# A change to a kernel

A Trainium2 kernel in raw Bass. Each change is traced through the code before it is run; then its result is given, and at the end why.

## The inputs

The reference program's inputs, by name, type and shape:

~~~text
x: float32 [6250, 256]
src: int32 [100000]
dst: int32 [100000]
edge_weight: float32 [100000]
L0_mix_W_qk: float32 [2, 256, 256]
L0_mix_b_qk: float32 [2, 256]
L0_mix_W_v: float32 [256, 256]
L0_mix_b_v: float32 [256]
L0_mix_gamma: float32 [256]
L0_mix_beta: float32 [256]
L0_ffn_gamma: float32 [256]
L0_ffn_beta: float32 [256]
L0_ffn_Wr: float32 [256, 8]
L0_ffn_br: float32 [8]
L0_ffn_W1: float32 [8, 256, 512]
L0_ffn_b1: float32 [8, 512]
L0_ffn_W2: float32 [8, 512, 256]
L0_ffn_b2: float32 [8, 256]
~~~

## The kernel

This version passes the check below. Parts that the changes do not touch are left out, as marked.

~~~python
from contextlib import ExitStack
import concourse.bass as bass
from concourse import mybir
F32 = mybir.dt.float32
BF16 = mybir.dt.bfloat16
I32 = mybir.dt.int32
U32 = mybir.dt.uint32
ALU = mybir.AluOpType
ACT = mybir.ActivationFunctionType
AX_X = mybir.AxisListType.X
P = 128
PI = 3.141592653589793
MAGIC = 12582912.0
TURN_HI = 6.28125
TURN_MID = 0.0019350051879882812
TURN_LO = 2.0 * PI - TURN_HI - TURN_MID
def gnn_layer(nc, x, src, dst, edge_weight, W_qk, b_qk, W_v, b_v, bn_gamma, bn_beta,
              gamma, beta, Wr, br, W1, b1, W2, b2, out):
    N, D = x.shape
    NE = src.shape[0]
    NX, _, H = W1.shape
    KB = D // P
    NT = (N + P - 1) // P
    FULL = N // P
    TAIL = N - FULL * P
# ... lines 26 to 31 stand in the diff
    CAP = P - 1
    G = 4
    NOROW = 512.0
    LEVELS = 6
    NEWT = 2 * LEVELS
# ... lines 37 to 50 left out
    assert EP * EL == NE and EL % BL == 0 and TAIL and D == 2 * P and H % P == 0 and MT <= P and 4 <= EARLY < LEAST and 3 * (EARLY - 1) >= NT - 1
    ctx = ExitStack()
    with ctx:
# ... lines 54 to 59 left out
        incl_d = dram("incl_d", [NB, BL])
        incl_out = incl_d.rearrange("(p c) l -> p (c l)", p=EP)
        ends_d = dram("ends_d", [EP, NB // EP])
        rec_d = dram("rec_d", [NE, REC])
        send_d = dram("send_d", [2 * HALF, DM])
        first_d = dram("first_d", [N, D])
        R1 = sb("R1", [P, NT * DM])
# ... lines 67 to 91 left out
        i_f, j_f, g_i, g_j, cnt, incl, theta, turn = [prep(EL, parts=EP) for _ in range(8)]
        i_raw, j_raw = incl.bitcast(I32), cnt.bitcast(I32)
        rec = prep(EL, REC, parts=EP)
# ... lines 95 to 102 left out
        rows = chunk(G, BL)
# ... lines 104 to 118 left out
        LmI = chunk(G, P)
        Yt = chunk(G, P)
# ... lines 121 to 135 left out
        addhi = Pacc.rearrange("p k d -> p (k d)")[:, DC:DC + DC // 2].bitcast(BF16)
        turned0 = soft(KB, D)
        late = Carve(R4)
        xt = [late(4, D) for _ in range(2)]
        squares = late(4, D)
        PT, lam = [squares[:, 2 * i:2 * i + 2, :] for i in range(2)]
        moe = Carve(R2)
        b2B = moe(NX, D)
        w1c = [moe(KB, H) for _ in range(2)]
        xm = [moe(DM) for _ in range(2)]
        xmT = [moe(D) for _ in range(2)]
        hT = [moe(H // P, P) for _ in range(2)]
# ... lines 148 to 200 left out
        poff = sb("poff", [P, 1])
# ... lines 202 to 242 left out
        o1 = [bank[h][:, 0:2 * P].rearrange("p (c n) -> p c n", c=2) for h in range(2)]
        o2 = [bank[2 + h][:, 0:2 * P].rearrange("p (c n) -> p c n", c=2) for h in range(2)]
        gb = [bank[5 + h].rearrange("p (c n) -> p c n", c=2) for h in range(2)]
        TB, apV, misc = bank[4], bank[5], bank[7]
        apM = [bank[6][:, 0:D], bank[5][:, D:2 * D]]
        S = {}
        for n in ("const consts tables edges keys_loaded wload xld0a xld0b xld1 xld2 xld3 xld4 xld5 xld_tail sines cnt_ready poff_ready counts_own dve act pool pe recs_out ends_in "
                  "xn_ready xT_psum xT_done keys_psum ebias_ready exp_done exT_psum exT_done "
                  "mix_psum mix_acc LT_psum o1_psum W_done o2_psum Y_done Jt_own V_psum V_done M_psum M_done "
                  "blk_seen rows_in pos_seen recs_in sought_next found_own flds_own flds_ready taken Ot_ready scaled_rows TB_psum marks_ready Lready B_own B_ready GT_psum GT_done Rt_ready ST_ready Y_ready D_psum D_done "
                  "incl_out ends_out rec_out rstd_ready stats_own setup_dve ngroups combT_ok comb_pe comb_dve parts_own setup_own wrg_ok x2_psum x2_done "
                  "std_need squared std_done scl_ready z_ready msk_ready rank_psum slot_ready "
                  "w_loaded bias_loaded ends_ready pads0 pads1 zeros_out entry_ready entry_psum tiles_ready top_sent next_sent gates_ok xt0 xt1 xm0 xm1 dest_ready back_own "
                  "xmT_psum xmT_done w1_own b1_loaded h_psum hT_done y_psum y_done ysc0 ysc1 "
                  "first0 first1 mixed u_done v_own t_done wexp_need wexp_done x_own r_own t_own "
                  "scan_ok angles_ok xstats_ok pn_ok pT_ok lamstats_ok bn_ok hits_own M_ready comb_moved addrow_ok addparts_ok parts_made dve_settled pool_settled idx_set empty_group swap_ready swapped").split():
# ... lines 259 to 264 left out
            def link(ins):
                n[0] += 1
                ins.then_inc(s, 1)
                eng.wait_ge(s, n[0])
            link.n = n
            return link
        def at_least(eng, s, v):
            if not isinstance(v, int) or v > 0:
# ... lines 273 to 278 stand in the diff
        a_tgt, a_oth, a_cs, a_co, a_lim, a_single = [ahead_fld[:, i, :] for i in range(6)]
        posA, posB = pos[:, 0, :], pos[:, 1, :]
        c_t, c_o, c_cs, c_co, c_last = [cur[:, i, :] for i in range(5)]
# ... lines 282 to 284 left out
        def reach(lv):
            return 2 << lv
# ... lines 287 to 298 left out
        def _(sp):
# ... lines 300 to 302 left out
            for half, part in enumerate("ab"):
                sp.dma_start(x_all[:, 4 * half:4 * half + 4, :], xg_src[:, 4 * half:4 * half + 4, :]).then_inc(S["xld0" + part], 16)
# ... lines 305 to 310 left out
            for dstt, s in ((wq, W_qk[0]), (wv, W_v)):
                sp.dma_start(dstt, s.rearrange("(k p) e -> p k e", p=P)).then_inc(S["wload"], 16)
            sp.dma_start(wr_s[:, :, :], Wr.rearrange("(k p) e -> p k e", p=P)).then_inc(S["wload"], 16)
            for dstt, s in ((bq_c, b_qk[0]), (bng_c, bn_gamma), (bnb_c, bn_beta), (gam_c, gamma), (bet_c, beta)):
                with nc.allow_non_contiguous_dma(reason="one column of a small vector"):
                    sp.dma_start(dstt[:, :], s.rearrange("(k p) -> p k", p=P)).then_inc(S["wload"], 16)
            for dstt, s, n in ((bvB, b_v, D), (brB, br, NX)):
                sp.dma_start(dstt[:, :], bcast_row(s, n)).then_inc(S["wload"], 16)
            with nc.allow_non_contiguous_dma(reason="one column of a small vector"):
# ... lines 320 to 334 stand in the diff
            for e in range(NX):
                if e:
                    sp.wait_ge(S["w_loaded"], 32 * e)
# ... lines 338 to 383 left out
        def _(pool):
            link = chain(pool, S["pool"])
            TSp, TTp = nc.gpsimd.tensor_scalar, nc.gpsimd.tensor_tensor
# ... lines 387 to 423 left out
            link(nc.gpsimd.tensor_scalar(sought[:, :], sought[:, :], 0.5, None, ALU.add))
            link(nc.gpsimd.tensor_scalar(minsub[:, :], prow[:, :], float(P - 1), None, ALU.is_ge))
            link(nc.gpsimd.tensor_scalar(maxsub[:, :], prow[:, :], 1.0, None, ALU.is_ge))
# ... lines 427 to 432 stand in the diff
            link(TSp(g_i, i_f, float(D), None, ALU.is_ge))
            link(TSp(g_j, j_f, float(D), None, ALU.is_ge))
            link(TTp(incl, g_i, g_j, ALU.add))
            TSp(cnt, incl, -1.0, 2.0, ALU.mult, ALU.add).then_inc(S["cnt_ready"], 1)
            link(TSp(rec[:, :, 0], i_f, float(D - 1), None, ALU.min))
            link(TSp(rec[:, :, 2], j_f, float(D - 1), None, ALU.min))
            link(nc.gpsimd.tensor_copy(rec[:, :, 6], g_i))
            link(TTp(rec[:, :, 1], rec[:, :, 2], rec[:, :, 0], ALU.subtract))
            link(TTp(g_j, i_f, j_f, ALU.subtract))
            link(TSp(rec[:, :, 7], g_j, 0.0, None, ALU.is_equal))
# ... lines 443 to 454 stand in the diff
            link(TSp(turn, theta, 0.0, None, ALU.max))
            link(TSp(part_turn, theta, 0.0, None, ALU.min))
            link(TTp(turn, turn, part_turn, ALU.subtract))
            link(TSp(turn, turn, -1.0, PI / 2, ALU.mult, ALU.add))
# ... lines 459 to 463 left out
            def gather_blocks(k):
                pool.wait_ge(S["blk_seen"], k + 1)
                settle(pool)
                nc.gpsimd.tensor_copy(sought_in[:, :], sought[:, :])
                found_by(k, 1, TSp(found[:, 0, :], seen[:, 0, :], 0.5, NB / 2.0, ALU.mult, ALU.add))
                found_by(k, 2, TSp(found[:, 1, :], found[:, 0, :], float(NB - 1), None, ALU.min))
                nc.gpsimd.tensor_copy(idx[:, 0, :], found[:, 1, :]).then_inc(S["idx_set"], 1)
                pool.wait_ge(S["idx_set"], k * 2 + 1)
                settle(pool)
                TSp(sought[:, :], sought[:, :], float(CAP * G), None, ALU.add).then_inc(S["sought_next"], 1)
                for g in range(G):
                    nc.gpsimd.indirect_dma_start(
                        out=rows[:, g, :], out_offset=None, in_=incl_d,
                        in_offset=bass.IndirectOffsetOnAxis(ap=idx[:, 0, g:g + 1], axis=0)).then_inc(S["rows_in"], 16)
            def gather_steps(k):
                pool.wait_ge(S["pos_seen"], k + 1)
                at_least(pool, S["flds_own"], k * PERF)
                settle(pool)
                TSp(found[:, 0, :], found[:, 1, :], float(BL), BL / 2.0, ALU.mult, ALU.add)
                found_by(k, 3, TSp(found[:, 2, :], seen[:, 1, :], 0.5, None, ALU.mult))
                found_by(k, 4, nc.gpsimd.tensor_tensor(found[:, 2, :], found[:, 2, :], found[:, 0, :], ALU.add))
                TSp(idx[:, 1, :], found[:, 2, :], float(NE - 1), None, ALU.min).then_inc(S["idx_set"], 1)
                pool.wait_ge(S["idx_set"], k * 2 + 2)
                settle(pool)
                for g in range(G):
                    nc.gpsimd.indirect_dma_start(
                        out=recs[:, g, :], out_offset=None, in_=rec_d,
                        in_offset=bass.IndirectOffsetOnAxis(ap=idx[:, 1, g:g + 1], axis=0)).then_inc(S["recs_in"], 16)
            def fields(k):
                def level(i, last):
                    last.then_inc(S["flds_own"], 1)
                    pool.wait_ge(S["flds_own"], k * PERF + i)
                    settle(pool)
                r_i, r_d, r_j, r_c, r_s, r_n, r_g, r_e = [recs[:, :, i] for i in range(REC)]
                pool.wait_ge(S["recs_in"], k * (16 * G) + 16 * G)
                at_least(pool, S["taken"], k)
                at_least(pool, S["TB_psum"], k)
                settle(pool)
                level(1, TTp(sub, slotnum[:, :], r_n, ALU.subtract))
                TSp(v1, sub, minsub[:, :], None, ALU.is_ge)
                TSp(v2, sub, maxsub[:, :], None, ALU.is_le)
                TSp(v3, slotnum[:, :], total[:, :], None, ALU.is_lt)
                TSp(a_lim, sub, -1.0, prow[:, :], ALU.mult, ALU.add)
                level(2, TTp(isj, sub, r_g, ALU.add))
                TTp(v1, v1, v2, ALU.mult)
                TSp(sg, isj, 2.0, -1.0, ALU.mult, ALU.add)
                TTp(twin, isj, r_e, ALU.mult)
                level(3, TTp(dj, isj, r_d, ALU.mult))
                TTp(v1, v1, v3, ALU.mult)
                TTp(a_oth, r_j, dj, ALU.subtract)
                TTp(sg, r_s, sg, ALU.mult)
                TTp(twin, twin, r_e, ALU.subtract)
                level(4, TTp(a_tgt, dj, r_i, ALU.add))
                TSp(a_single, twin, 1.0, None, ALU.add)
                TTp(a_cs, r_c, v1, ALU.mult)
                TTp(a_co, sg, v1, ALU.mult)
                level(5, TSp(a_tgt, a_tgt, -NOROW, None, ALU.add))
                level(6, TTp(a_tgt, a_tgt, v1, ALU.mult))
                TSp(slotnum[:, :], slotnum[:, :], float(CAP * G), None, ALU.add)
# ... lines 523 to 535 stand in the diff
            nc.gpsimd.memset(keep[:, :, :], 1.0)
            nc.gpsimd.tensor_copy(col0b, col0[:, :])
            nc.gpsimd.tensor_scalar(ident2, ident[:, :], 2.0, None, ALU.mult)
# ... lines 539 to 547 stand in the diff
                fields(k + 2)
                gather_steps(k + 3)
                gather_blocks(k + 4)
            pool.wait_ge(S["recs_in"], n * (16 * G) + 3 * 16 * G)
# ... lines 552 to 556 left out
            for i in range(3):
                part = addparts[32 * i:32 * i + 1, :]
                pl(nc.gpsimd.tensor_copy(addhi, addrow))
                pl(nc.gpsimd.tensor_copy(part, addhi[32 * i:32 * i + 1, :]))
                if i < 2:
                    pl(TTp(addrow, addrow, addhi, ALU.subtract))
# ... lines 563 to 573 left out
            def send_back(i, b, into):
                pool.wait_ge(S["y_done"], i + 3)
                settle(pool)
                nc.gpsimd.indirect_dma_start(
                    out=into, out_offset=bass.IndirectOffsetOnAxis(ap=dest_now[b][:, :], axis=0),
                    in_=yb[b], in_offset=None, bounds_check=N - 1, oob_is_err=False).then_inc(S[f"ysc{b}"], 16)
            def fetch_first(i, b, n):
                pool.wait_ge(S["dest_ready"], i + 1)
                at_least(pool, S["mixed"], n)
# ... lines 583 to 615 left out
            pairs = pool.value_load(pairs_i[0:1, 1:2], min_val=2 * LEAST, max_val=MT // 2)
            for b in range(2):
                pool.wait_ge(S[f"ysc{b}"], pairs * 16)
                settle(pool)
# ... lines 620 to 628 stand in the diff
                t0, t1 = BATCH[i]
                nc.scalar.activation(stdv[:, t0:t1], mv[:, t0:t1, 1], ACT.Sqrt, bias=eps).then_inc(S["act"], 1)
            def norm_rows(q, b, W=GRP):
                nt, r = (W + P - 1) // P, W % P or P
                at_least(act, S["mix_psum"], q - 2)
# ... lines 634 to 638 left out
            def search(k, gs):
                at_least(act, S["sought_next"], k)
                for g in gs:
                    last = nc.scalar.activation(junk[:, g, :], ends, ACT.Sign, bias=sought[:, g:g + 1], scale=-1.0,
                                                accum_out=seen[:, 0, g:g + 1])
                if gs[-1] == G - 1:
                    last.then_inc(S["blk_seen"], 1)
            def search_in(k, gs):
                act.wait_ge(S["rows_in"], k * (16 * G) + 16 * G)
                for g in gs:
                    last = nc.scalar.activation(rows[:, g, :], rows[:, g, :], ACT.Sign, bias=sought_in[:, g:g + 1], scale=-1.0,
                                                accum_out=seen[:, 1, g:g + 1])
                if gs[-1] == G - 1:
                    last.then_inc(S["pos_seen"], 1)
            def turned_in(q, W=GRP):
                act.wait_ge(S["xT_psum"], q + 1)
                for kb in range(KB):
                    last = nc.scalar.activation(xnT[:, kb, bass.ds(q * GRP, W)], bank[kb][:, 0:W], ACT.Copy)
                last.then_inc(S["xT_done"], 1)
            def exps(q, W=GRP):
                act.wait_ge(S["ebias_ready"], q + 1)
                at_least(act, S["exT_psum"], q)
# ... lines 661 to 665 left out
            def mix_step(q, b):
                norm_rows(q + 2, (b + 2) % 3, TAIL if isinstance(q, int) and q + 2 == NG12 else GRP)
                turned_in(q + 2, TAIL if isinstance(q, int) and q + 2 == NG12 else GRP)
# ... lines 669 to 677 left out
            mix_step(0, 0)
            exps(1)
            mix_step(1, 1)
# ... lines 681 to 683 left out
            mix_step(2, 2)
            exps(3)
            mix_step(3, 0)
# ... lines 687 to 689 left out
            search(0, range(G))
            act.wait_ge(S["rstd_ready"], 4)
            for q in range(4, NG12 - 1):
                mix_step(q, q % 3)
                exps(q + 1)
                if q == 4:
                    act.wait_ge(S["angles_ok"], 1)
# ... lines 697 to 712 stand in the diff
                act.wait_ge(S["V_psum"], k * G + (g + 1))
                nc.scalar.activation(Vs[:, :], apV[:, 0:D], ACT.Copy).then_inc(S["V_done"], 1)
            def moved_GT(k):
                for h in range(2):
                    act.wait_ge(S["GT_psum"], k * 2 + (h + 1))
                    nc.scalar.activation(GT[:, 2 * h:2 * h + 2, :], gb[h], ACT.Copy).then_inc(S["GT_done"], 1)
            def better(k, lv):
                into = Yt if lv < LEVELS - 1 else Jt
                d = reach(lv)
                if lv == LEVELS - 1:
                    act.wait_ge(S["Jt_own"], k + 1)
                for hf in range(2):
                    act.wait_ge(S["o2_psum"], k * NEWT + (2 * lv + hf + 1))
                    nc.scalar.activation(into[0:P - d, 2 * hf:2 * hf + 2, d:P], o2[hf][0:P - d, :, d:P], ACT.Copy).then_inc(S["Y_done"], 1)
            def inverse_so_far(k):
                act.wait_ge(S["Y_done"], k * NEWT + (2 * LEVELS))
                nc.scalar.activation(Jt[:, :, :], Yt[:, :, :], ACT.Copy).then_inc(S["Jt_own"], 1)
            def scaled(k, which, gs):
                act.wait_ge(S["Ot_ready" if which else "Rt_ready"], k + 1)
                if which == 0:
# ... lines 733 to 735 left out
                into, ones_, by = ((Bmat, Rt, c_cs), (Both, Ot, c_co))[which]
                for g in gs:
                    last = nc.scalar.activation(into[:, g, :], ones_[:, g, :], ACT.Copy, scale=by[:, g:g + 1])
                last.then_inc(S["scaled_rows"], 1)
            def last_writes(k):
                act.wait_ge(S["Rt_ready"], k + 1)
                act.wait_ge(S["M_psum"], k * (2 * G) + 2 * G)
                for g in range(G):
                    last = nc.scalar.activation(STm[:, g, :], Rt[:, g, :], ACT.Copy, scale=c_last[:, g:g + 1])
                last.then_inc(S["ST_ready"], 1)
            act.sem_inc(S["Y_done"], 2)
            act.wait_ge(S["empty_group"], 1)
            act.sem_inc(S["ST_ready"], 1)
            with loop(act, 0, n) as k:
                moved_GT(k)
                search(k + 4, (0, 1))
                better(k, 0)
                apply_v(k, 0)
                search(k + 4, (2, 3))
                scaled(k, 0, (0, 1))
                better(k, 1)
                search_in(k + 3, (0, 1))
# ... lines 758 to 760 left out
                search_in(k + 3, (2, 3))
# ... lines 762 to 778 left out
            nc.scalar.activation(comb[:, :, 0:D], bank[0].rearrange("p (a b) -> p a b", a=KB), ACT.Copy).then_inc(S["comb_moved"], 1)
            def norms(q, nt=4, r=P):
# ... lines 781 to 783 left out
                for t in range(at, at + nt):
                    last = nc.scalar.activation(squares[0:r, t - at, :], row_all[0:r, t, 0:D], ACT.Square, bias=row_all[0:r, t, MEAN:MEAN + 1], scale=-1.0,
# ... lines 786 to 812 left out
            def moe_gelu(i, b):
                e = act.value_load(ttab[0:1, 0, bass.ds(i, 1)], min_val=0, max_val=NX - 1)
                at_least(act, S["y_psum"], i)
# ... lines 816 to 838 left out
        def _(dve):
# ... lines 840 to 856 left out
            def scales(i):
                dve.wait_ge(S["act"], i + 1)
                t0, t1 = BATCH[i]
                own(nc.vector.reciprocal(rstd[:, t0:t1], stdv[:, t0:t1]))
                STT(nmr[:, t0:t1], mv[:, t0:t1, 0], -1.0, rstd[:, t0:t1], ALU.mult, ALU.mult).then_inc(S["rstd_ready"], 1)
            row_stats("xld0a", 0, 4).then_inc(S["xstats_ok"], 1)
            scales(0)
            row_stats("xld0b", 4, 8)
            row_stats("xld1", 8, 16).then_inc(S["xstats_ok"], 1)
            scales(1)
# ... lines 867 to 871 left out
            def maxima(q, W=GRP):
# ... lines 873 to 878 left out
                at_least(dve, S["exp_done"], q)
                TT(new_m[:, :], run_m[:, :], grp_m[:, :], ALU.max).then_inc(S["dve"], 1)
                dve.wait_ge(S["dve"], n0 + 2)
                TT(dm[:, :], run_m[:, :], new_m[:, :], ALU.subtract)
                TT(ebias[:, :], bk_c[:, :], new_m[:, :], ALU.subtract).then_inc(S["dve"], 1)
                dve.wait_ge(S["dve"], n0 + 3)
                nc.vector.tensor_copy(run_m[:, :], new_m[:, :])
                TT(ebias[:, :], ebias[:, :], bk_c[:, :], ALU.subtract).then_inc(S["ebias_ready"], 1)
# ... lines 887 to 898 left out
            def weighted_sum(q):
                dve.wait_ge(S["mix_psum"], q + 1)
# ... lines 901 to 903 left out
                last.then_inc(S["mix_acc"], 1)
            def mix_step(q, b):
                const = isinstance(q, int)
                if not const or q > 0:
                    weighted_sum(q - 1)
                turned_exps(q, TAIL if const and q == NG12 else GRP)
                if not const or q + 1 <= NG12:
                    maxima(q + 1, TAIL if const and q + 1 == NG12 else GRP)
            dve.wait_ge(S["keys_loaded"], 32)
            maxima(0)
# ... lines 914 to 929 stand in the diff
            scales(3)
            def mix_steps(lo, hi):
                with loop(dve, lo, hi) as k:
                    for b in range(3):
                        mix_step(k * 3 + (b + 1), (b + 1) % 3)
# ... lines 935 to 947 left out
            def take_fields(k):
                dve.wait_ge(S["flds_ready"], k + 1)
                nc.vector.tensor_copy(fld[:, 0:6, :].rearrange("p a g -> p (a g)"), ahead_fld.rearrange("p a g -> p (a g)"))\
                    .then_inc(S["taken"], 1)
                dve.wait_ge(S["taken"], k + 1)
# ... lines 953 to 972 left out
                dve.wait_ge(S["marks_ready"], k + 1)
            def other_part(k):
                for g in range(G):
                    last = STT(othpart[:, g, :], seenat[:, G + g, :], co[:, g:g + 1], ident[:, :], ALU.mult, ALU.subtract)
                done(k, 4, last)
            def build_L(k):
                for g in range(G):
                    last = STT(LmI[:, g, :], seenat[:, g, :], cs[:, g:g + 1], othpart[:, g, :], ALU.mult, ALU.add)
                last.then_inc(S["Lready"], 1)
            def find_last(k):
                dve.wait_ge(S["D_psum"], k + 1)
                STT(lastw, misc[:, G * KB:G * KB + G], 0.0, single, ALU.is_equal, ALU.mult).then_inc(S["swap_ready"], 1)
            def first_guess(k):
                dve.wait_ge(S["LT_psum"], k + 1)
                at_least(dve, S["Jt_own"], k)
                TT(Yt[:, :, :], TB[:, :].rearrange("p (g n) -> p g n", g=G),
                   ident2.rearrange("p (a n) -> p a n", a=1).broadcast_to([P, G, P]), ALU.add).then_inc(S["Y_ready"], 1)
            def swap(k):
                dve.wait_ge(S["swap_ready"], k + 1)
                dve.wait_ge(S["ST_ready"], k + 1)
                for dst_, s_ in ((c_t, tgt), (c_o, oth), (c_cs, csb), (c_co, cob), (c_last, lastw)):
# ... lines 994 to 996 left out
            def factor(k, lv):
                for hf in range(2):
                    dve.wait_ge(S["o1_psum"], k * NEWT + (2 * lv + hf + 1))
                    w = P - reach(lv)
                    TT(Wc[:, 2 * hf:2 * hf + 2, 0:w], o1[hf][:, :, 0:w], over_tiles(ident2[:, 0:w], 2),
                       ALU.add).then_inc(S["W_done"], 1)
# ... lines 1003 to 1010 left out
            def rows_read(k):
                dve.wait_ge(S["scaled_rows"], k * 4 + 4)
                TT(Bmat[:, :, :], Bmat[:, :, :], Both[:, :, :], ALU.add).then_inc(S["B_ready"], 1)
            def apply_m(k, g):
                for kb in range(KB):
                    dve.wait_ge(S["M_psum"], k * (2 * G) + (2 * g + kb + 1))
                    last = STT(Mrot[:, kb, :], Mrot[:, kb, :], keep[:, g, kb:kb + 1], apM[kb], ALU.mult, ALU.add)
                last.then_inc(S["M_done"], 1)
            def kept(k):
                dve.wait_ge(S["M_done"], k * G + (G + 1))
# ... lines 1021 to 1032 stand in the diff
            find_latest(0)
            mark_latest(0)
            mix_step(NG12, NG12 % 3)
            other_part(0)
            build_L(0)
            weighted_sum(NG12)
            dve.wait_ge(S["M_ready"], 1)
            dve.wait_ge(S["mix_acc"], NG12 + 1)
            dve.sem_inc(S["M_done"], 1)
# ... lines 1042 to 1045 left out
            with loop(dve, 0, n) as k:
                k1 = k + 1
                swap(k)
                take_fields(k1)
                slot_masks(k1)
# ... lines 1051 to 1053 left out
                find_hits(k1, (0, 1))
                factor(k, 1)
                apply_m(k, 0)
                find_hits(k1, (2, 3))
                factor(k, 2)
                find_latest(k1)
                apply_m(k, 1)
                factor(k, 3)
                mark_latest(k1)
# ... lines 1063 to 1072 stand in the diff
            link = chain(dve, S["setup_dve"])
            dve.wait_ge(S["wload"], 16 * 10)
            for kb in range(KB):
                last = TS(wrg[:, kb, :], wr_s[:, kb, :], gam_c[:, kb:kb + 1], None, ALU.mult)
            last.then_inc(S["wrg_ok"], 1)
            link(nc.vector.reciprocal(rsum[:, :], ssum[:, :]))
            dve.wait_ge(S["mix_acc"], NG12 + 1)
# ... lines 1080 to 1108 left out
            for kb in range(KB):
                last = TS(lam[:, kb, :], lam[:, kb, :], mvl[:, kb, 0:1], small[:, 8 + kb:9 + kb], ALU.subtract, ALU.mult)
# ... lines 1111 to 1133 left out
            dve.wait_ge(S["M_done"], n * G + (G + 1))
# ... lines 1135 to 1176 left out
            def choose(q, nt=4, r=P):
# ... lines 1178 to 1186 left out
                TT(topd[0:r, first_tile(q):first_tile(q) + nt], top[0:r, 0:nt, 1], top[0:r, 0:nt, 0], ALU.subtract)
# ... lines 1188 to 1213 left out
            tl(TT(upto[:, :], base18[:, :], start18[:, :], ALU.subtract))
# ... lines 1215 to 1220 left out
            tl(STT(ntile[:, :, NX], pairs12[:, :], 2.0, tiles12[:, :], ALU.mult, ALU.subtract))
# ... lines 1222 to 1247 left out
            def numbers_back(i, b, k):
                dve.wait_ge(S["dest_ready"], i + 1)
                at_least(dve, S[f"ysc{b}"], k * 16)
# ... lines 1251 to 1256 left out
            def expert_columns(i, b):
                e = expert_of(i)
                at_least(dve, S["h_psum"], (i - 1) * 2)
# ... lines 1260 to 1319 left out
        def _(pe):
            link = chain(pe, S["pe"])
            mm, tr = nc.tensor.matmul, nc.tensor.transpose
# ... lines 1323 to 1330 left out
            def keys(q, W=GRP):
                pe.wait_ge(S["xT_done"], q + 1)
                at_least(pe, S["exp_done"], q)
                for db in range(KB):
                    for kb in range(KB):
                        last = mm(bank[2 + db][:, 0:W], wk[:, kb, db * P:(db + 1) * P],
# ... lines 1337 to 1345 left out
            def weigh(q, b, W=GRP):
                nt, r = (W + P - 1) // P, W % P or P
                pe.wait_ge(S["exT_done"], q + 1)
                at_least(pe, S["mix_acc"], q)
                for kb in range(KB):
                    for t in range(nt):
                        last = mm(bank[6][:, kb * D:(kb + 1) * D], exT[0:r, t, kb * P:(kb + 1) * P], xng[b][0:r, t, :],
                                  start=(t == 0), stop=(t == nt - 1))
                last.then_inc(S["mix_psum"], 1)
            def mix_step(q, b):
                const = isinstance(q, int)
                turn_exps(q, TAIL if const and q == NG12 else GRP)
                if not const or q + 1 <= NG12:
                    keys(q + 1, TAIL if const and q + 1 == NG12 else GRP)
                if not const or q + 2 <= NG12:
                    turn_in(q + 2, (b + 2) % 3, TAIL if const and q + 2 == NG12 else GRP)
                weigh(q, b, TAIL if const and q == NG12 else GRP)
            turn_in(0, 0)
            pe.wait_ge(S["keys_loaded"], 32)
            keys(0)
# ... lines 1366 to 1375 stand in the diff
                    for b in range(3):
                        mix_step(k * 3 + (b + 1), (b + 1) % 3)
            mix_steps(1, (NG12 - 3) // 3)
            def spread_targets(k):
                pe.wait_ge(S["flds_ready"], k + 1)
                for g in range(G):
                    last = mm(spread_into(k)[:, g * P:(g + 1) * P], tb16[:, g:g + 1].broadcast_to([P, P]), identb[:, :],
                              start=True, stop=True)
                last.then_inc(S["TB_psum"], 1)
            def apply_v(k, g):
                pe.wait_ge(S["M_done"], k * G + (g + 1))
                pe.wait_ge(S["GT_done"], k * 2 + (g // 2 + 1))
                for kb in range(KB):
                    last = mm(apV[:, 0:D], GT[:, g, kb * P:(kb + 1) * P], Mrot[:, kb, :], start=(kb == 0), stop=(kb == KB - 1))
                last.then_inc(S["V_psum"], 1)
            def apply_m(k, g):
                pe.wait_ge(S["V_done"], k * G + (g + 1))
# ... lines 1393 to 1395 left out
                for rb in range(KB):
                    mm(apM[rb], STm[:, g, rb * P:(rb + 1) * P], Vs[:, :], start=True, stop=True).then_inc(S["M_psum"], 1)
            def turn_L(k):
                pe.wait_ge(S["Lready"], k + 1)
                for g in range(G):
                    last = tr(TB[:, g * P:(g + 1) * P], LmI[:, g, :], ident[:, :])
                last.then_inc(S["LT_psum"], 1)
            def count_later(k):
                pe.wait_ge(S["marks_ready"], k + 1)
                for g in range(G):
                    last = mm(misc[:, G * KB + g:G * KB + g + 1], seenat[:, g, :], onesb[:, 0:1], start=True, stop=True)
                last.then_inc(S["D_psum"], 1)
            def count_writes(k):
                pe.wait_ge(S["Rt_ready"], k + 1)
                for g in range(G):
                    for kb in range(KB):
                        mm(misc[:, g * KB + kb:g * KB + kb + 1], Rt[:, g, kb * P:(kb + 1) * P], last16[:, g:g + 1],
                           start=True, stop=True)
            def transform(k):
                pe.wait_ge(S["M_done"], k * G + 1)
                pe.wait_ge(S["B_ready"], k + 1)
                for g in range(G):
                    if g % 2 == 0:
                        pe.wait_ge(S["Y_done"], k * NEWT + (g // 2 + 1))
                    for kb in range(KB):
                        last = mm(gb[g // 2][:, g % 2, kb * P:(kb + 1) * P], Bmat[:, g, kb * P:(kb + 1) * P], Jt[:, g, :],
# ... lines 1422 to 1424 left out
            def residual(k, lv):
                for hf in range(2):
                    if lv == 0:
                        pe.wait_ge(S["Y_ready"], k + 1)
                    else:
                        pe.wait_ge(S["Y_done"], k * NEWT + (2 * lv + hf + 1))
                    w = P - reach(lv)
                    for g in (2 * hf, 2 * hf + 1):
                        last = mm(o1[hf][:, g % 2, 0:w], Yt[:, g, :], LmI[:, g, 0:w], start=True, stop=True)
                    last.then_inc(S["o1_psum"], 1)
            def better(k, lv):
                for hf in range(2):
                    pe.wait_ge(S["W_done"], k * NEWT + (2 * lv + hf + 1))
                    if lv == 0:
                        pe.wait_ge(S["Y_done"], k * NEWT + (hf + 1))
                    d = reach(lv)
# ... lines 1441 to 1448 stand in the diff
            count_later(0)
            n = pe.value_load(n_groups_i[0:1, 0:1], min_val=1, max_val=4 * NE)
            with loop(pe, 0, n) as k:
                transform(k)
                residual(k, 0)
                spread_targets(k + 1)
# ... lines 1455 to 1468 left out
                apply_v(k, 3)
                better(k, 4)
                apply_m(k, 3)
# ... lines 1472 to 1479 stand in the diff
            for src_, bk in ((Pacc, 0), (wq, 1)):
                for a in range(KB):
                    for b in range(KB):
# ... lines 1483 to 1485 left out
            def values(db):
                for kb in range(KB):
                    last = mm(bank[2][:, db * D:(db + 1) * D], PT[:, kb, db * P:(db + 1) * P], wv[:, kb, :],
# ... lines 1489 to 1496 left out
            for kb in range(KB):
                mm(bank[3][:, 0:NX], ones[:, :], wrg[:, kb, :], start=(kb == 0), stop=(kb == KB - 1))
            for kb in range(KB):
                mm(bank[3][:, NX:2 * NX], bet_c[:, kb:kb + 1].broadcast_to([P, P]), wr_s[:, kb, :], start=(kb == 0), stop=(kb == KB - 1))
# ... lines 1501 to 1504 left out
            for rb in range(KB):
                for kb in range(KB):
                    mm(bank[3][:, 2 * NX + rb:2 * NX + rb + 1], bn[:, kb, rb * P:(rb + 1) * P], bq_c[:, kb:kb + 1],
                       start=(kb == 0), stop=(kb == KB - 1))
            for kb in range(KB):
                last = mm(bank[2][:, 0:D], bq_c[:, kb:kb + 1].broadcast_to([P, P]), bn[:, kb, :],
# ... lines 1511 to 1513 left out
            for ib in range(KB):
                for kb in range(KB):
                    last = mm(bank[0][:, ib * D:(ib + 1) * D], wqT[:, kb, ib * P:(ib + 1) * P], bn[:, kb, :],
# ... lines 1517 to 1519 left out
            for a in range(KB):
                last = mm(bank[7][:, 0:NX], add_c[:, a:a + 1].broadcast_to([P, P]), comb[:, a, D + NX:AVG],
# ... lines 1522 to 1524 left out
            for rb in range(KB):
                for kb in range(KB):
                    last = mm(bank[1][:, rb * D:(rb + 1) * D], bn[:, kb, rb * P:(rb + 1) * P], wqT[:, kb, :],
                              start=(kb == 0), stop=(kb == KB - 1))
            last.then_inc(S["pe"], 1)
            pe.wait_ge(S["M_done"], n * G + (G + 1))
# ... lines 1531 to 1535 left out
            for ib in range(KB):
                for a in range(KB):
                    last = mm(bank[6][:, ib * NX:(ib + 1) * NX], turned0[:, a, ib * P:(ib + 1) * P], comb[:, a, D + NX:AVG],
# ... lines 1539 to 1542 left out
            def sum_pe(q, h):
# ... lines 1544 to 1547 left out
                for t in range(2 * h, min(2 * h + 2, nt)):
                    into = sums[j % 3][0:r, t % 2, :]
                    mm(into, onesb[0:96, 0:r], addparts[:, :], start=True, stop=False)
                    for kb in range(KB):
                        at = (first_tile(q) + t) * P
                        last = mm(into, xnT[:, kb, at:at + r], comb[:, kb, :], start=False, stop=(kb == KB - 1))
                last.then_inc(S["x2_psum"], 1)
            def rank_pe(q):
                pe.wait_ge(S["msk_ready"], q + 1)
                mm(bank[6][:, 0:5 * 2 * NR], trib[:, :], ohb[:, :, :].rearrange("p t e -> p (t e)"), start=True, stop=False)
                for t in range(4):
                    last = mm(bank[6][:, (t + 1) * 2 * NR:5 * 2 * NR].rearrange("p (t e) -> p t e", e=2 * NR), onesb[:, :],
# ... lines 1560 to 1578 left out
            def turn_x(i, b, uses):
                pe.wait_ge(S[f"xm{b}"], uses * 16 + 16)
                at_least(pe, S["xmT_done"], i - 1)
# ... lines 1582 to 1584 left out
            def first_product(i, b):
                pe.wait_ge(S["xmT_done"], i + 1)
                pe.wait_ge(S["w1_own"], i + 1)
                at_least(pe, S["hT_done"], i)
                for c in range(H // P):
                    for kb in range(KB):
                        last = mm(bank[2 + 2 * b + c // 2][:, (c % 2) * P:(c % 2 + 1) * P], w1c[b][:, kb, c * P:(c + 1) * P],
# ... lines 1592 to 1594 left out
            def second_product(i, b):
# ... lines 1596 to 1598 left out
                for c in range(H // P):
                    last = mm(bank[6 + b][:, 0:D], hT[b][:, c, :],
# ... lines 1601 to 1620 left out
_INS = ["x", "src", "dst", "edge_weight", "L0_mix_W_qk", "L0_mix_b_qk", "L0_mix_W_v", "L0_mix_b_v", "L0_mix_gamma",
# ... lines 1622 to 1638 left out
~~~

## The check

Each version is built for the chip and then run in the instruction-level simulator with its race detector on. The run must end, and the outputs must be finite and agree with the reference within bounds. A version can fail by a data race, a semaphore race, a deadlock, NaN or inf, wrong values, a read of memory that it has not written, or a refusal by the build. The simulator fills memory that was never written with NaN and refuses most reads of bytes that still belong to an earlier tile.

## Change 1, to the kernel above

~~~diff
--- before.py
+++ after.py
@@ -26,6 +26,7 @@
     EPS = 1e-5
     EP = 125
     EL = NE // EP
+    EVEN = EP - EP % 16
     BL = 200
     NB = NE // BL
     REC = 8
@@ -273,6 +274,8 @@
                 eng.wait_ge(s, v)
         def settle(eng):
             eng.sem_inc(S["dve_settled"] if eng is nc.vector else S["pool_settled"], 1)
+        def parts_of(v):
+            return v[0:EVEN], v[EVEN:EP]
         def bcast_row(ap, n):
             return ap.rearrange("(a n) -> a n", a=1).broadcast_to([P, n])
         tgt, oth, cs, co, lim, single, csb, cob, lastw, sub, v1, v2, v3, isj, sg, twin, dj = [fld[:, i, :] for i in range(17)]
@@ -320,15 +323,18 @@
                 sp.dma_start(b1c[:, :, :].rearrange("p e c -> p (e c)"), b1.rearrange("e (c p) -> p (e c)", p=P)).then_inc(S["b1_loaded"], 16)
             sp.wait_ge(S["recs_out"], 1)
             with nc.allow_non_contiguous_dma(reason="four words per partition"):
-                sp.dma_start(ends_d, incl.rearrange("p (c l) -> p c l", l=BL)[:, :, BL - 1]).then_inc(S["ends_out"], 16)
-            sp.dma_start(incl_out, incl[:, :]).then_inc(S["incl_out"], 16)
-            sp.wait_ge(S["ends_out"], 16)
+                for into, out_of in zip(parts_of(ends_d), parts_of(incl.rearrange("p (c l) -> p c l", l=BL)[:, :, BL - 1])):
+                    sp.dma_start(into, out_of).then_inc(S["ends_out"], 16)
+            sp.wait_ge(S["ends_out"], 32)
             sp.wait_ge(S["xn_ready"], 3)
             sp.dma_start(ends, ends_d.rearrange("a b -> (a b)").rearrange("(o n) -> o n", o=1).broadcast_to([P, NB])).then_inc(S["ends_in"], 16)
+            for into, out_of in zip(parts_of(incl_out), parts_of(incl[:, :])):
+                sp.dma_start(into, out_of).then_inc(S["incl_out"], 16)
             sp.wait_ge(S["sines"], 2)
-            sp.dma_start(rec_d.rearrange("(p l) r -> p (l r)", p=EP), rec.rearrange("p l r -> p (l r)")).then_inc(S["rec_out"], 16)
-            sp.wait_ge(S["rec_out"], 16)
-            sp.wait_ge(S["incl_out"], 16)
+            for into, out_of in zip(parts_of(rec_d.rearrange("(p l) r -> p (l r)", p=EP)), parts_of(rec.rearrange("p l r -> p (l r)"))):
+                sp.dma_start(into, out_of).then_inc(S["rec_out"], 16)
+            sp.wait_ge(S["rec_out"], 32)
+            sp.wait_ge(S["incl_out"], 32)
             sp.wait_ge(S["mix_acc"], NG12 + 1)
             sp.wait_ge(S["recs_in"], 3 * 16 * G)
             sp.wait_ge(S["rows_in"], 4 * 16 * G)
@@ -427,6 +433,8 @@
             link(nc.gpsimd.tensor_scalar(start18[:, :], base18[:, :], 0.5 - P / 2, None, ALU.add))
             pool.wait_ge(S["const"], 7)
             pool.sem_inc(S["tables"], 1)
+            for dstt, s in ((i_raw, src), (j_raw, dst), (theta, edge_weight)):
+                nc.gpsimd.dma_start(dstt, s.rearrange("(p l) -> p l", p=EP)).then_inc(S["edges"], 16)
             pool.wait_ge(S["edges"], 48)
             link(nc.gpsimd.tensor_copy(i_f, i_raw))
             link(nc.gpsimd.tensor_copy(j_f, j_raw))
@@ -443,12 +451,11 @@
             part_turn = i_f
             link(TSp(turn, theta, 1.0 / (2 * PI), MAGIC, ALU.mult, ALU.add))
             link(TSp(turn, turn, -MAGIC, None, ALU.add))
+            pool.wait_ge(S["scan_ok"], 1)
+            pool.wait_ge(S["poff_ready"], 1)
+            link(TSp(incl, incl, poff[0:EP, :], None, ALU.add))
+            TTp(rec[:, :, 5], incl, cnt, ALU.subtract).then_inc(S["recs_out"], 1)
             for part in (TURN_HI, TURN_MID, TURN_LO):
-                if part == TURN_MID:
-                    pool.wait_ge(S["scan_ok"], 1)
-                    pool.wait_ge(S["poff_ready"], 1)
-                    link(TSp(incl, incl, poff[0:EP, :], None, ALU.add))
-                    TTp(rec[:, :, 5], incl, cnt, ALU.subtract).then_inc(S["recs_out"], 1)
                 link(TSp(part_turn, turn, -part, None, ALU.mult))
                 link(TTp(theta, theta, part_turn, ALU.add))
             link(TSp(theta, theta, 3.1415925, -3.1415925, ALU.min, ALU.max))
@@ -523,13 +530,16 @@
                 level(7, TSp(a_tgt, a_tgt, NOROW, None, ALU.add))
                 nc.gpsimd.tensor_copy(tb16, a_tgt).then_inc(S["flds_ready"], 1)
             pool.wait_ge(S["ngroups"], 1)
-            pool.wait_ge(S["incl_out"], 16)
+            pool.wait_ge(S["incl_out"], 32)
             n = pool.value_load(n_groups_i[0:1, 0:1], min_val=1, max_val=4 * NE)
             gather_blocks(0)
-            pool.wait_ge(S["rec_out"], 16)
+            pool.wait_ge(S["rec_out"], 32)
             gather_steps(0)
             gather_blocks(1)
             fields(0)
+            gather_steps(1)
+            gather_blocks(2)
+            fields(1)
             pool.wait_ge(S["xn_ready"], NG12 + 1)
             nc.gpsimd.memset(Bmat[:, :, :], 0.0)
             nc.gpsimd.memset(Jt[:, :, :], 0.0)
@@ -539,9 +549,6 @@
             nc.gpsimd.memset(STm[:, :, :], 0.0).then_inc(S["empty_group"], 1)
             pool.wait_ge(S["empty_group"], 1)
             pool.sem_inc(S["B_ready"], 1)
-            gather_steps(1)
-            gather_blocks(2)
-            fields(1)
             gather_steps(2)
             gather_blocks(3)
             with loop(pool, 0, n) as k:
@@ -620,9 +627,6 @@
         @block.scalar
         def _(act):
             eps, eps_sq = small[:, 0:1], small[:, 12:13]
-            act.wait_ge(S["xld0b"], 16)
-            for dstt, s in ((i_raw, src), (j_raw, dst), (theta, edge_weight)):
-                act.dma_start(dstt, s.rearrange("(p l) -> p l", p=EP)).then_inc(S["edges"], 16)
             act.wait_ge(S["consts"], 1)
             def deviations(i):
                 act.wait_ge(S["xstats_ok"], i + 1)
@@ -697,16 +701,16 @@
                     nc.scalar.activation(rec[:, :, 4], theta[:, :], ACT.Sin).then_inc(S["sines"], 1)
                     nc.scalar.activation(rec[:, :, 3], turn[:, :], ACT.Sin).then_inc(S["sines"], 1)
                 if q == 5:
+                    search_in(0, range(G))
+                if q == 6:
                     search(1, range(G))
-                if q == 6:
-                    search_in(0, range(G))
+                if q == 7:
+                    search(2, range(G))
                 if q == 8:
-                    search(2, range(G))
-                if q == 9:
                     search_in(1, range(G))
             search(3, range(G))
+            search_in(2, range(G))
             exps(NG12, TAIL)
-            search_in(2, range(G))
             act.wait_ge(S["ngroups"], 1)
             n = act.value_load(n_groups_i[0:1, 0:1], min_val=1, max_val=4 * NE)
             def apply_v(k, g):
@@ -914,16 +918,16 @@
             row_stats("xld2", 16, 24)
             mix_step(0, 0)
             row_stats("xld3", 24, 32).then_inc(S["xstats_ok"], 1)
-            mix_step(1, 1)
-            scales(2)
             dve.wait_ge(S["cnt_ready"], 1)
             nc.vector.tensor_tensor_scan(incl, ones[0:EP, 0:1].broadcast_to([EP, EL]), cnt, 0.0, ALU.mult, ALU.add)\
                 .then_inc(S["scan_ok"], 1)
+            mix_step(1, 1)
+            scales(2)
             row_stats("xld4", 32, 40)
-            mix_step(2, 2)
             dve.wait_ge(S["pe"], 1)
             nc.vector.tensor_copy(poff[:, :], misc[:, 0:1]).then_inc(S["poff_ready"], 1)
             nc.vector.tensor_copy(total[:, :], misc[:, 1:2]).then_inc(S["counts_own"], 1)
+            mix_step(2, 2)
             row_stats("xld5", 40, 48)
             tail_stats().then_inc(S["xstats_ok"], 1)
             mix_step(3, 0)
@@ -1021,12 +1025,12 @@
                 TS(keep[:, :, :], misc[:, 0:G * KB].rearrange("p (g k) -> p g k", g=G), -1.0, 1.0, ALU.mult,
                    ALU.add).then_inc(S["D_done"], 1)
                 dve.wait_ge(S["D_done"], k + 1)
+            take_fields(0)
             mix_step(NG12 - 2, (NG12 - 2) % 3)
             for kb in range(KB):
                 last = nc.vector.tensor_copy(Mrot[:, kb, kb * P:(kb + 1) * P], ident[:, :])
             last.then_inc(S["M_ready"], 1)
             dve.wait_ge(S["xn_ready"], NG12 + 1)
-            take_fields(0)
             slot_masks(0)
             find_hits(0, range(G))
             mix_step(NG12 - 1, (NG12 - 1) % 3)
@@ -1063,10 +1067,10 @@
                 apply_m(k, 2)
                 factor(k, 4)
                 other_part(k1)
-                rows_read(k)
+                build_L(k1)
                 apply_m(k, 3)
                 factor(k, 5)
-                build_L(k1)
+                rows_read(k)
                 find_last(k1)
                 kept(k)
                 first_guess(k1)
@@ -1366,10 +1370,10 @@
             turn_in(1, 1)
             mix_step(0, 0)
             mix_step(1, 1)
-            mix_step(2, 2)
             pe.wait_ge(S["scan_ok"], 1)
             mm(misc[:, 0:1], tri[0:EP, :], incl[:, EL - 1:EL], start=True, stop=True)
             mm(misc[:, 1:2], ones[0:EP, :], incl[:, EL - 1:EL], start=True, stop=True).then_inc(S["pe"], 1)
+            mix_step(2, 2)
             mix_step(3, 0)
             def mix_steps(lo, hi):
                 with loop(pe, lo, hi) as k:
@@ -1441,8 +1445,8 @@
                     for g in (2 * hf, 2 * hf + 1):
                         last = mm(o2[hf][0:P - d, g % 2, d:P], Wc[:, g, 0:P - d], Yt[:, g, d:P], start=True, stop=True)
                     last.then_inc(S["o2_psum"], 1)
+            spread_targets(0)
             mix_step(NG12 - 2, (NG12 - 2) % 3)
-            spread_targets(0)
             mix_step(NG12 - 1, (NG12 - 1) % 3)
             mix_step(NG12, NG12 % 3)
             turn_L(0)
@@ -1472,8 +1476,8 @@
                 residual(k, 5)
                 count_writes(k)
                 count_later(k + 1)
+                turn_L(k + 1)
                 better(k, 5)
-                turn_L(k + 1)
             transform(n)
             pe.wait_ge(S["wload"], 16 * 10)
             pe.wait_ge(S["pn_ok"], 1)
~~~

### Trace

1. Hunks, in diff order.
 - `EVEN = 125 - 125 % 16 = 112`; `parts_of(v)` splits partitions 0:112 and 112:125.
 - SP: the stores to `ends_d`, `incl_out` and `rec_d` become two DMAs each (32 on `ends_out`, `incl_out`, `rec_out`); the `incl_out` store moves behind the `ends` load.
 - Pool issues the three `edges` loads (ACT did); the `poff` add and `recs_out` move before the TURN loop.
 - Pool: waits of 32; `gather_steps(1)`, `gather_blocks(2)`, `fields(1)` move before the `xn_ready` wait.
 - ACT: loads and the `xld0b` wait removed; searches reordered over q.
 - DVE: scan before `mix_step(1, 1)`, `poff` copies before `mix_step(2, 2)`; `take_fields(0)` before `mix_step(NG12 - 2)`.
 - DVE loop: `build_L(k1)` before `apply_m(k, 3)`, `rows_read(k)` after `factor(k, 5)`.
 - PE: count matmuls before `mix_step(2, 2)`; `spread_targets(0)` earlier; `turn_L(k + 1)` before `better(k, 5)`.

2. Split stores: can a wait pass before both halves land? Each half adds 16, and the waits are 32 in total on SP and pool. The Trainium skill states that intermediate DMA semaphore values say nothing about which bytes landed and only the full count does; 32 is the full sum of both, and nothing else printed increments these three. Partitions 0:112 and 112:125 cover 125 without overlap. SP waits for `recs_out`, which follows the linked write of `incl`. Closed by `sp.wait_ge(S["rec_out"], 32)` and `pool.wait_ge(S["incl_out"], 32)`.

3. Edge loads on the pool queue: `i_raw` and `j_raw` are bitcasts of `incl` and `cnt`. The readers `tensor_copy(i_f, i_raw)` and the rest follow `pool.wait_ge(S["edges"], 48)`, three loads of 16. The lost `xld0b` wait concerned x loads; lines that could alias the prep memory are left out. The loads are plain, with no cast of a printed kind.

4. Scan and counts. Pool writes `incl` under link, then `cnt` with `cnt_ready`. DVE scans with `scan_ok`; PE reads column EL-1 into `misc` and gives `pe` 1; DVE copies `poff` and gives `poff_ready`; pool then adds `poff` to `incl`. Is there a cycle? PE reaches the count after `mix_step(1, 1)`, whose DVE part precedes the DVE wait on `pe`. DVE needs nothing from PE's `mix_step(2, 2)` before that wait. The chain runs forward. Moving the pool waits before the TURN loop delays `angles_ok` and with it `sines`.

5. ACT searches. Order now: search(0); q=5 search_in(0); q=6 search(1); q=7 search(2); q=8 search_in(1); then search(3), search_in(2).
 - search_in(0) waits `rows_in` 64, from gather_blocks(0), which needs `blk_seen` 1 from search(0).
 - search(1) waits `sought_next` 1, same producer.
 - search(2) waits `sought_next` 2 from gather_blocks(1), which follows gather_steps(0) (`pos_seen` 1, given at q=5) and needs `blk_seen` 2 (q=6).
 - search_in(1) waits `rows_in` 128 from the same gather.
 - search(3) waits `sought_next` 3 from gather_blocks(2), behind fields(0) and gather_steps(1) (`pos_seen` 2 at q=8), needing `blk_seen` 3 from q=7.
 Each producer is earlier, so no cycle. Overwrites of `seen[:, 0]` by search(2) come after the `sought_next` that follows the reads.

6. `fields(1)` before the `xn_ready` wait needs `taken` 1 and `TB_psum` 1. DVE's `take_fields(0)` and PE's `spread_targets(0)` now stand before `mix_step(NG12 - 2)` and need only `flds_ready` 1, which rests on ACT q=6. ACT gets through q=6 without that mix step. No deadlock. `spread_into` is left out; `fields(0)` already used `fld` before that wait.

7. Loop reorder, DVE order in trip k: `factor(k, 4)`, `other_part(k1)`, `build_L(k1)`, `apply_m(k, 3)`, `factor(k, 5)`, `rows_read(k)`. `build_L` writes `LmI[:, g, :]`, all 128 columns, for four g. `LmI = chunk(G, P)` is one buffer with no index by k. Who still reads group k's `LmI`? PE's `residual(k, lv)`: `mm(o1[hf][:, g % 2, 0:w], Yt[:, g, :], LmI[:, g, 0:w], ...)`. For lv=5, reach is 64 and w = 64, so `residual(k, 5)` reads columns 0:64 of every g.

8. Is `residual(k, 5)` ordered before `build_L(k1)`? Take k=0. `factor(0, 4)` waits `o1_psum` 9 and 10, which come from `residual(0, 4)`, and gives `W_done` 9 and 10. PE's `better(0, 4)` waits those, ACT moves the result and gives `Y_done`, and `residual(0, 5)` waits `Y_done` 11 and 12 (`k * NEWT + (2 * lv + hf + 1)`). So `residual(0, 5)` comes after `factor(0, 4)`, through three engines. Meanwhile DVE goes on to `other_part(1)` and `build_L(1)`; neither waits for `o1_psum` 11 or 12. `other_part` reads `seenat` and signals through `done(k, 4, last)`, DVE's own step.

9. In the old order `build_L(k1)` stood after `factor(k, 5)`, whose `o1_psum` waits of 11 and 12 cover both halves of `residual(k, 5)`. The new order takes that cover away. Could an unprinted step close it? A wait for `residual(k, 5)` before `build_L(k1)` would have to sit between `factor(k, 4)` and `build_L(k1)`; the printed statements there are only `other_part(k1)`, and its body is printed in full. `done` is not printed, but it closes `other_part`'s own result. The reverse order, PE waiting for `build_L` before `residual(k, 5)`, is absent as well: `Lready` is waited on in `turn_L`, after `residual(k, 5)`. So an SBUF write on DVE and a read on PE touch the same bytes with no ordering. On a likely schedule the write wins, and residual 5 of group k would use group k+1's matrix.

10. Remaining moves. `turn_L(k + 1)` before `better(k, 5)` writes TB and reads `LmI` after `Lready`; `better(k, 5)` touches `o2`, `Wc`, `Yt`, so it is disjoint. `rows_read` later only delays `B_ready`, wanted by `transform(k + 1)`; no cycle, because PE's `apply_m(k, 3)` and `residual(k, 5)`, which DVE now waits for before `rows_read(k)`, do not wait for it.

11. Weighing: setup counts and waits close as far as the printed lines go. The unordered `LmI` accesses occur on every loop trip, first trip included, whichever engine arrives first, so the race detector should report them before any value comparison. Forecast: a data race on `LmI` between `build_L(k1)` and `residual(k, 5)`.

Verdict before the run: it fails with a data race (chance of passing: 4 in 100).

### Result

The version failed with a data race.

~~~text
RaceCondition: Single-core race (core 0)
READ(R1) without proper synchronization with prior op WRITE(R1) which is DVE instruction #381, but this READ is only synchronized with DVE instructions through #376.
Prior Instruction I-3144 : DVE TensorScalarPtr wait:S[s_hits_own]>=R[DVE_tmp_3141] out=[dt.float32@R1_set+5572:[[12838, 128], [1, 128]]] in=[dt.bfloat16@R1_set+9096:[[25676, 128], [1, 128]], dt.float32@R1_set+2340:[[12838, 128], [1, 1]], dt.float32@R1_set+5060:[[12838, 128], [1, 128]]] op0=AluOpType.mult reverse0=False op1=AluOpType.add reverse1=False apply_transpose=False is_tensor_scalar_addr=False is_scalar_tensor_tensor=True is_tensor_tensor_scan=False negate_second_output=False 
Current Instruction I-5036 :  PE Matmult wait:S[s_Y_done]>=R[PE_tmp_5033] out=[dt.float32@banks0_set:[[1024, 128], [1, 64]]] in=[dt.float32@R1_set+5572:[[12838, 128], [1, 64]], dt.float32@R1_set+6084:[[12838, 128], [1, 128]]] start_tensor_calc=True stop_tensor_calc=True tile_size=(128, 128) tile_position=(0, 0) 
~~~

## Trying a fix

Steps 8 and 9 found it: DVE #381 (I-3144) is `build_L(k1)` writing `LmI`, and PE's I-5036, 64 columns wide, is `residual(k, 5)`. The same slip, contrary to step 10: early `turn_L` lets `first_guess(k1)` overwrite `Yt` under `better(k, 5)`; a wait on `o2_psum` mends that.

~~~diff
--- before.py
+++ after.py
@@ -989,4 +989,5 @@
             def first_guess(k):
                 dve.wait_ge(S["LT_psum"], k + 1)
+                at_least(dve, S["o2_psum"], k * NEWT)
                 at_least(dve, S["Jt_own"], k)
                 TT(Yt[:, :, :], TB[:, :].rearrange("p (g n) -> p g n", g=G),
@@ -1068,7 +1069,7 @@
                 factor(k, 4)
                 other_part(k1)
-                build_L(k1)
                 apply_m(k, 3)
                 factor(k, 5)
+                build_L(k1)
                 rows_read(k)
                 find_last(k1)
~~~

`factor(k, 5)` waits for both halves of `residual(k, 5)`, so `build_L(k1)` follows the last read of `LmI`. Twelve `o2_psum` increments per group make `k * NEWT` cover `better(k, 5)` before `Yt` is rewritten. `Lready` then rests on nothing behind `turn_L`, and `W_done` precedes it, so no cycle arises. Left-out loop lines and the moved setup, whose values were never compared, are the remaining risk. A pass is likely. Chance of passing: 84 in 100.

The patched version passed the check.

The patched version passes: `build_L(k1)` behind the `o1_psum` waits of `factor(k, 5)` cures the `LmI` race on the program itself (it was not run on a chip). The count in the try needs its indices apart: in `first_guess(k)` the wait for `k * NEWT` covers `better(k - 1, 5)`, so in `first_guess(k1)` it is `k1 * NEWT` and covers `better(k, 5)`. The `o2_psum` wait was not tested alone, and no run showed a race on `Yt`; the code gives the reason for it. Given up is the early `build_L`. For `Yt`, putting `turn_L(k + 1)` back behind `better(k, 5)` would serve too.

## Why change 1 failed

Two engines that touch the same bytes of a single buffer, at least one of them writing, need a semaphore path between the two accesses. Before the change, the `o1_psum` waits of `factor(k, 5)` protected `LmI`, and `turn_L(k + 1)` behind `better(k, 5)` let `LT_psum` protect `Yt`.

The rule comes from the code and the message. The values could come out wrong on a chip too: the Trainium skill's architecture overview calls unsynchronised access a real hazard.

The trace in hindsight. The forecast was right, and by the right cause. Steps 7 to 9 decided it, and their counts of `o1_psum`, `W_done` and `Y_done` recount correctly.

Step 10 is incomplete: it compares `turn_L(k + 1)` with `better(k, 5)` but never asks which later writer relied on their old order; `first_guess(k1)` writing `Yt` did. Step 9 rested on the left-out body of `done`; the `s_hits_own` wait on I-3144 fits its reading. Steps 3 and 6 left memory aliasing and the left-out `spread_into` open; the failing run does not settle them, but the patched version keeps those moves and passed, so the check found no fault in them.

To carry over. When a write to a single buffer moves ahead of a wait on another engine's progress, list every reader and writer that wait covered; when a signalling instruction moves earlier on its own engine, check which later accesses on other engines took its signal as proof that the work it passed was done.
